# A change to a kernel

A Trainium2 kernel in Tile. Each change is traced through the code before it is run; then its result is given, and at the end why.

## The inputs

The reference program's inputs, by name, type and shape:

~~~text
x: float32 [1875, 256]
src: int32 [31875]
dst: int32 [31875]
edge_attr_32: float32 [31875, 32]
edge_type_8: int32 [31875]
edge_weight: float32 [31875]
L0_gnn_W1: float32 [4, 256, 256]
L0_gnn_b1: float32 [4, 256]
L0_gnn_W2: float32 [4, 256, 256]
L0_gnn_b2: float32 [4, 256]
L0_gnn_eW: float32 [4, 32, 256]
L0_gnn_eb: float32 [4, 256]
L0_gnn_eps: float32 [4]
L0_gnn_gamma: float32 [4, 256]
L0_gnn_beta: float32 [4, 256]
L0_ffn_attention_mask: float32 [8, 1, 1, 256]
L0_ffn_wr: float32 [256, 1]
L0_ffn_br: float32 [1]
L0_ffn_w1: float32 [256, 1024]
L0_ffn_b1: float32 [1024]
L0_ffn_w2: float32 [1024, 256]
L0_ffn_b2: float32 [256]
L1_gnn_W: float32 [8, 256, 256]
L1_gnn_attn_src: float32 [8, 32]
L1_gnn_attn_dst: float32 [8, 32]
L1_ffn_gate_w: float32 [256, 8]
L1_ffn_gate_b: float32 [8]
L1_ffn_w1: float32 [8, 256, 1024]
L1_ffn_b1: float32 [8, 1024]
L1_ffn_w2: float32 [8, 1024, 256]
L1_ffn_b2: float32 [8, 256]
L2_gnn_W1: float32 [256, 256]
L2_gnn_b1: float32 [256]
L2_gnn_W2: float32 [256, 256]
L2_gnn_b2: float32 [256]
L2_ffn_Wr: float32 [256, 8]
L2_ffn_br: float32 [8]
L2_ffn_ln_g: float32 [8, 256]
L2_ffn_ln_b: float32 [8, 256]
L2_ffn_W1: float32 [8, 256, 1024]
L2_ffn_b1: float32 [8, 1024]
L2_ffn_W2: float32 [8, 1024, 256]
L2_ffn_b2: float32 [8, 256]
L3_gnn_W: float32 [256, 256]
L3_gnn_b: float32 [256]
L3_ffn_gate_w: float32 [256, 16]
L3_ffn_gate_b: float32 [16]
L3_ffn_w1: float32 [16, 256, 512]
L3_ffn_b1: float32 [16, 512]
L3_ffn_w2: float32 [16, 512, 256]
L3_ffn_b2: float32 [16, 256]
L3_ffn_gamma: float32 [256]
L3_ffn_beta: float32 [256]
~~~

## The kernel

This version passes the check below. Parts that the changes do not touch are left out, as marked.

~~~python
from contextlib import ExitStack
import numpy as np
import concourse.bass as bass
import concourse.tile as tile
from concourse import mybir
from concourse._compat import with_exitstack
F32 = mybir.dt.float32
I32 = mybir.dt.int32
BF16 = mybir.dt.bfloat16
AF = mybir.ActivationFunctionType
ALU = mybir.AluOpType
AX = mybir.AxisListType
PSUM = bass.MemoryType.PSUM
DRAM = bass.MemoryType.DRAM
P = 128
N = 1875
NT = 15
NP = NT * P
E = 31875
ET = 250
EP = ET * P
D = 256
KD = D // P
ED = 32
# ... lines 25 to 28 left out
CW = CH * P
EG = 10
R, H, HD = 8, 8, 32
CAP = 293
LN_EPS = 1e-5
BIG = 1e30
FMAX = 3.4028234663852886e38
WT = 18
WLAST = 12
WIN = [WT] * (NT - 1) + [WLAST]
WCOL = sum(WIN)
WG = 7
GN = 16
GT = 3
NG = NP // GN
GP = P // GN
GCOL = NG * GT
SL = 256
# ... lines 47 to 50 left out
    return bass.AP(tensor=ap.tensor, offset=ap.offset, ap=[[0, P], [1, n]])
def by_tile(ap):
    return ap.rearrange("(t p) d -> p t d", p=P)
class Net:
    def __init__(self, ctx, tc, a, out):
        self.tc, self.nc, self.a, self.out = tc, tc.nc, a, out
        self.const = ctx.enter_context(tc.tile_pool(name="const", bufs=1))
        self.dram = ctx.enter_context(tc.tile_pool(name="dram", bufs=1, space=DRAM))
        self.groups = []
        self.constants()
    def constants(self):
# ... lines 62 to 71 left out
        nc.gpsimd.iota(jp, pattern=[[1, P]], base=0, channel_multiplier=-1,
                       allow_small_or_imprecise_dtypes=True)
        self.ident = const.tile([P, P], F32, name="ident")
        nc.vector.tensor_scalar(self.ident, jp, 0.0, None, op0=ALU.is_equal)
        self.before = const.tile([P, P], F32, name="before")
        nc.vector.tensor_scalar(self.before, jp, 0.0, None, op0=ALU.is_lt)
# ... lines 78 to 87 left out
        nc.gpsimd.iota(self.pcol, pattern=[[0, 1]], base=0, channel_multiplier=1,
                       allow_small_or_imprecise_dtypes=True)
        self.rank = const.tile([P, 16], F32, name="rank")
        nc.gpsimd.iota(self.rank, pattern=[[1, 16]], base=-100, channel_multiplier=0,
                       allow_small_or_imprecise_dtypes=True)
        self.steps = const.tile([P, 64], F32, name="steps")
        nc.gpsimd.iota(self.steps, pattern=[[1, 64]], base=0, channel_multiplier=0,
                       allow_small_or_imprecise_dtypes=True)
        self.token = const.tile([P, NT], F32, name="token")
        nc.gpsimd.iota(self.token, pattern=[[P, NT]], base=0, channel_multiplier=1,
                       allow_small_or_imprecise_dtypes=True)
# ... lines 99 to 111 left out
        self.deg = const.tile([P, NT], F32, name="deg")
    def plan(self):
# ... lines 114 to 117 left out
        with tc.tile_pool(name="pl", bufs=1) as sb, tc.tile_pool(
            name="plp", bufs=2, space=PSUM
        ) as ps:
# ... lines 121 to 126 left out
            rows = sb.tile([half, 2, 5, P], F32, name="rows")
# ... lines 128 to 156 left out
            st = sb.tile([1, NT + 3], F32, name="st")
            nc.vector.tensor_copy(st, tot[0:1, :])
            n = sb.tile([1, NT], F32, name="n")
            nc.vector.tensor_tensor(n[:, 0:NT - 1], st[:, 1:NT], st[:, 0:NT - 1], ALU.subtract)
            nc.vector.tensor_scalar(n[:, NT - 1:NT], st[:, NT - 1:NT], -1.0,
                                    float(E + P * (WT - WLAST)), op0=ALU.mult, op1=ALU.add)
            most = sb.tile([1, 5], F32, name="most")
            nc.vector.tensor_reduce(most[:, 0:1], n, AX.X, ALU.max)
            nc.vector.tensor_scalar(most[:, 0:1], most[:, 0:1], float(P * WT), None, op0=ALU.is_le)
            nc.vector.tensor_scalar(most[:, 1:4], st[:, NT:NT + 3], 0.5, None, op0=ALU.is_lt)
# ... lines 167 to 169 left out
            nc.vector.tensor_scalar(self.starts[:, 0:NT - 1], st[:, 0:NT - 1], float(EP - P * WT),
                                    None, op0=ALU.min)
            nc.vector.tensor_scalar(self.starts[:, NT - 1:NT], st[:, NT - 1:NT],
                                    float(EP - P * WLAST), None, op0=ALU.min)
    def windows(self):
        nc, tc, a = self.nc, self.tc, self.a
        one = self.wpool
        i32 = {n: one.tile([P, WCOL], I32, name=f"w_{n}") for n in ("src", "tsrc")}
        self.wsrc, self.wtsrc = i32["src"], i32["tsrc"]
        self.wdst = one.tile([P, WCOL], F32, name="w_dst")
        self.wtype = one.tile([P, WCOL], F32, name="w_type")
        self.wwt = one.tile([P, WCOL], F32, name="w_wt")
        self.wfirst = one.tile([P, WCOL], F32, name="w_first")
        self.wlast = one.tile([P, WCOL], F32, name="w_last")
        self.iota = one.tile([P, P], F32, name="iota")
        nc.gpsimd.iota(self.iota, pattern=[[1, P]], base=0, channel_multiplier=0,
                       allow_small_or_imprecise_dtypes=True)
        with tc.tile_pool(name="wn", bufs=1) as sb, tc.tile_pool(
            name="wnp", bufs=3, space=PSUM
        ) as ps:
            first = sb.tile([P, NT, WT], F32, name="firstnode")
            nc.gpsimd.iota(first, pattern=[[P, NT], [0, WT]], base=0, channel_multiplier=0,
                           allow_small_or_imprecise_dtypes=True)
            first = first.rearrange("p t j -> p (t j)")
            groups = [list(range(g, min(g + WG, NT))) for g in range(0, NT, WG)]
            starts = []
            for t in range(NT):
                starts.append(nc.values_load(
                    self.starts[0:1, t:t + 1], engines=[mybir.EngineType.SP], min_val=0,
                    max_val=EP - P * WIN[t],
                    skip_runtime_bounds_check_because="counts of edges, held to the range"))
            for ts in groups:
                n = sum(WIN[t] for t in ts)
                c0 = ts[0] * WT
                w = sb.tile([n, 7, P], F32, name=f"rows{ts[0]}")
                for t in ts:
                    r = (t - ts[0]) * WT
                    nc.sync.dma_start(
                        w[r:r + WIN[t], 0:5, :],
                        self.lin[:, bass.ds(starts[t], P * WIN[t])].rearrange(
# ... lines 210 to 215 left out
                cs = slice(c0, c0 + n)
                for i, out in enumerate((self.wsrc, self.wtsrc, self.wdst, self.wtype, self.wwt,
                                         self.wfirst, self.wlast)):
                    pt = ps.tile([P, n], F32, name="wcol")
                    nc.tensor.transpose(pt, w[:, i, :], self.ident[:n, :n])
                    if i == 2:
                        nc.vector.tensor_tensor(out[:, cs], pt, first[:, cs], ALU.subtract)
# ... lines 223 to 226 left out
    def group_rows(self, one, sb, ps):
        nc = self.nc
        self.grow = one.tile([P, GCOL], F32, name="g_row")
        self.gcol = one.tile([P, GCOL], F32, name="g_col")
        self.gwt = one.tile([P, GCOL], F32, name="g_wt")
        less = sb.tile([P, NT, GP], F32, name="g_less")
        for j in range(GP):
            lt = sb.tile([P, WCOL], F32, name="g_lt", bufs=2)
            nc.vector.tensor_scalar(lt, self.wdst, float(j * GN), None, op0=ALU.is_lt)
            n = (NT - 1) * WT
            nc.vector.tensor_reduce(less[:, :NT - 1, j:j + 1],
                                    lt[:, :n].rearrange("p (t j) -> p t j", j=WT), AX.X, ALU.add)
            nc.vector.tensor_reduce(less[:, NT - 1, j:j + 1], lt[:, n:], AX.X, ALU.add)
        pc = ps.tile([P, 2, GN * NT], F32, name="padj").rearrange("p i n -> p (i n)")[:, :NG]
        nc.tensor.matmul(pc, self.ones, less.rearrange("p t g -> p (t g)"), start=True, stop=True)
        at = sb.tile([1, NT, GP], F32, name="g_at")
        nc.vector.tensor_copy(at, self.starts[0:1, 0:NT, None].to_broadcast([1, NT, GP]))
        nc.vector.tensor_tensor(at, at, pc[0:1, :].rearrange("p (t g) -> p t g", g=GP), ALU.add)
        start = one.tile([1, NG], I32, name="g_start")
        nc.vector.tensor_scalar(start, at.rearrange("p t g -> p (t g)"), float(EP - GT * P), None,
                                op0=ALU.min)
        self.grows = []
        step = NG // 3
        n = step * GT
        for q in range(3):
            w = one.tile([n, 3, P], F32, name=f"g_rows{q}")
            for g in range(step):
                v = nc.values_load(start[0:1, q * step + g:q * step + g + 1],
                                   engines=[mybir.EngineType.SP], min_val=0, max_val=EP - GT * P,
                                   skip_runtime_bounds_check_because="counts of edges, held to the range")
                self.later(nc.sync.dma_start(
                    w[g * GT:(g + 1) * GT, :, :],
                    self.lin[0:5:2, bass.ds(v, GT * P)].rearrange("i (u p) -> u i p", p=P)))
            self.grows.append(w)
    def group_columns(self, q, sb, ps):
        nc = self.nc
        n = NG // 3 * GT
        w = self.grows[q]
        first = sb.tile([P, NG // 3, GT], F32, name="g_first")
        self.later(nc.gpsimd.iota(first, pattern=[[GN, NG // 3], [0, GT]], base=q * GN * (NG // 3),
                                  channel_multiplier=0, allow_small_or_imprecise_dtypes=True))
        cs = slice(q * n, (q + 1) * n)
        src = sb.tile([P, n], I32, name="g_src")
        high = sb.tile([P, n], I32, name="g_high")
        highf = sb.tile([P, n], F32, name="g_highf")
        for i in range(3):
            pt = ps.tile([P, 2, GN * NT], F32, name="padj").rearrange("p i n -> p (i n)")[:, :n]
            nc.tensor.transpose(pt, w[:, i, :], self.ident[:n, :n])
            if i == 0:
                nc.vector.tensor_copy(src, pt)
                nc.vector.tensor_scalar(high, src, P.bit_length() - 1, None,
                                        op0=ALU.logical_shift_right)
                nc.vector.tensor_copy(highf, high)
                nc.vector.scalar_tensor_tensor(self.grow[:, cs], highf, -float(P), pt,
                                               op0=ALU.mult, op1=ALU.add)
            elif i == 1:
                nc.vector.tensor_tensor(self.gcol[:, cs], pt, first.rearrange("p g u -> p (g u)"),
                                        ALU.subtract)
                nc.vector.scalar_tensor_tensor(self.gcol[:, cs], self.gcol[:, cs], float(NT),
# ... lines 286 to 321 stand in the diff
            self.layer0_ffn()
            self.fast_layer1_gnn()
            self.layer1_ffn()
            self.degrees()
            self.fast_layer2_gnn()
            self.layer2_ffn()
            self.fast_layer3_gnn()
            self.layer3_ffn()
        self.store()
    def slow(self):
        self.first_edges()
        self.prepare_experts()
        self.layer0_gnn()
        self.layer0_ffn()
        self.layer1_gnn()
        self.layer1_ffn()
        self.layer2_gnn()
        self.layer2_ffn()
# ... lines 340 to 346 left out
    def member(self, out, c, weighted=False):
        nc = self.nc
        if weighted:
            nc.vector.tensor_scalar(out, self.iota, self.wdst[:, c:c + 1], self.wwt[:, c:c + 1],
                                    op0=ALU.is_equal, op1=ALU.mult)
        else:
            nc.vector.tensor_scalar(out, self.iota, self.wdst[:, c:c + 1], None, op0=ALU.is_equal)
    def norm_rows(self, out, x, sb):
        nc = self.nc
        st = sb.tile([P, 6], F32, name="n_st")
        mv = sb.tile([P, 2], F32, name="n_mv")
        nc.vector.bn_stats(st, x)
        nc.vector.bn_aggr(mv, st)
        ve = sb.tile([P, 1], F32, name="n_ve")
        nc.vector.tensor_scalar(ve, mv[:, 1:2], LN_EPS, None, op0=ALU.add)
        rs = sb.tile([P, 1], F32, name="n_rs")
        self.rsqrt(rs, ve, sb)
        nc.vector.tensor_scalar(out, x, mv[:, 0:1], rs, op0=ALU.subtract, op1=ALU.mult)
    def turned(self, out, x, ps, tag="mm"):
        nc = self.nc
        t = ps.tile([P, KD, P], F32, name=tag)
        for c in range(KD):
            nc.tensor.transpose(t[:, c, :], x[:, c * P:(c + 1) * P], self.ident)
        nc.scalar.copy(out, t)
    def fast_layer0_gnn(self):
        nc, tc, a = self.nc, self.tc, self.a
        with ExitStack() as ctx:
            one = ctx.enter_context(tc.tile_pool(name="q1", bufs=1))
            wp = ctx.enter_context(tc.tile_pool(name="qw", bufs=2))
            y = one.tile([P, NT, D], F32, name="y")
            self.adj = self.dram.tile([NT, P, NT, P], F32, name="adj")
            self.wide = one.tile([P, GN * NT], F32, name="wide")
            nc.gpsimd.iota(self.wide, pattern=[[1, GN * NT]], base=0, channel_multiplier=0,
                           allow_small_or_imprecise_dtypes=True)
            h = one.tile([P, NT, D], F32, name="hres")
            tables = [self.dram.tile([NP, D], F32, name=f"qt{l}") for l in range(4)]
            ebs = []
            for l in range(4):
                ebs.append(self.vector_row(one, a["L0_gnn_eb"][l], f"eb{l}"))
            with tc.tile_pool(name="qn", bufs=1) as sb:
                self.layernorm(y, self.x, sb)
                t0 = sb.tile([P, NT, D], F32, name="tab0")
                nc.vector.tensor_tensor(t0, y, ebs[0][:, None, :].to_broadcast([P, NT, D]),
                                        ALU.add)
                nc.sync.dma_start(by_tile(tables[0]), t0)
            starts = self.windows()
            w = self.gine_weights(0, wp)
# ... lines 394 to 401 stand in the diff
                "mm": ctx.enter_context(tc.tile_pool(name="qx", bufs=1, space=PSUM)),
                "ad": ctx.enter_context(tc.tile_pool(name="qd", bufs=1, space=PSUM)),
                "st": ctx.enter_context(tc.tile_pool(name="qt", bufs=1)),
# ... lines 405 to 418 stand in the diff
        w = {
            "w1": self.weight(wp, a["L0_gnn_W1"][l], "w1"),
            "w2": self.weight(wp, a["L0_gnn_W2"][l], "w2"),
            "b1": self.vector_col(wp, a["L0_gnn_b1"][l], D, "b1"),
            "b2": self.vector_row(wp, a["L0_gnn_b2"][l], "b2"),
            "eps": self.vector_row(wp, a["L0_gnn_eps"][l:l + 1], "eps", 1),
            "gam": self.vector_row(wp, a["L0_gnn_gamma"][nxt], "gam"),
            "bet": self.vector_row(wp, a["L0_gnn_beta"][nxt], "bet"),
        }
        nc.vector.tensor_scalar(w["eps"], w["eps"], 1.0, None, op0=ALU.add)
        ew = wp.tile([P, D], F32, name="ew")
        for i in range(4):
# ... lines 431 to 515 stand in the diff
        width = D + H
        table = self.dram.tile([R * NP, width], F32, name="rq_h")
        with ExitStack() as ctx:
            keep = ctx.enter_context(tc.tile_pool(name="rq0", bufs=1))
            adst = keep.tile([P, NT, R, H], F32, name="adst")
            with ExitStack() as c2:
                one = c2.enter_context(tc.tile_pool(name="rq1", bufs=1))
                sb = c2.enter_context(tc.tile_pool(name="rq2", bufs=2))
                ps = c2.enter_context(tc.tile_pool(name="rqp", bufs=2, space=PSUM))
                att = one.tile([P, KD, 2 * H], F32, name="att")
                nc.vector.memset(att, 0.0)
                for i, n in enumerate(("L1_gnn_attn_src", "L1_gnn_attn_dst")):
                    for h in range(H):
                        q = (h % 4) * HD
                        nc.sync.dma_start(att[q:q + HD, h // 4, i * H + h:i * H + h + 1],
                                          a[n][h:h + 1, :].rearrange("o d -> d o"))
                xl = one.tile([P, NT, D], F32, name="xl")
                self.layernorm(xl, self.x, one)
                xT = one.tile([P, KD, NP], F32, name="xT")
                self.transposed(xT, xl, ps)
                for r in range(R):
# ... lines 537 to 540 left out
                    for c in range(KD):
                        pa = ps.tile([P, 2 * H], F32, name="pa")
                        for kc in range(KD):
                            nc.tensor.matmul(pa, w[:, kc, c * P:(c + 1) * P], att[:, kc, :],
                                             start=kc == 0, stop=kc == KD - 1)
                        nc.vector.tensor_copy(wx[:, c, D:], pa)
                    hr = sb.tile([P, NT, width], F32, name="hr")
                    for t in range(NT):
# ... lines 549 to 552 left out
                        nc.scalar.copy(hr[:, t, :], p[:, :width])
                        nc.vector.tensor_copy(adst[:, t, r, :], p[:, width:])
                    nc.sync.dma_start(by_tile(table[r * NP:(r + 1) * NP, :]), hr)
            with ExitStack() as c2:
                one = c2.enter_context(tc.tile_pool(name="rq3", bufs=1))
                hot = one.tile([P, WCOL, R], F32, name="typehot")
                nc.vector.tensor_tensor(
                    hot, self.iota[:, None, :R].to_broadcast([P, WCOL, R]),
                    self.wtype[:, :, None].to_broadcast([P, WCOL, R]), ALU.is_equal)
# ... lines 562 to 567 left out
                pools = {
                    "g": c2.enter_context(tc.tile_pool(name="rqg", bufs=4)),
                    "k": c2.enter_context(tc.tile_pool(name="rqk", bufs=3)),
                    "s": c2.enter_context(tc.tile_pool(name="rqs", bufs=2)),
                    "o": c2.enter_context(tc.tile_pool(name="rqo", bufs=1)),
                    "b": c2.enter_context(tc.tile_pool(name="rqb", bufs=2)),
                    "pt": c2.enter_context(tc.tile_pool(name="rqt", bufs=2, space=PSUM)),
                    "pz": c2.enter_context(tc.tile_pool(name="rqz", bufs=2, space=PSUM)),
                    "pm": c2.enter_context(tc.tile_pool(name="rqm", bufs=1, space=PSUM)),
                    "pa": c2.enter_context(tc.tile_pool(name="rqa", bufs=2, space=PSUM)),
                }
                stage = {}
                for t in range(NT + 2):
# ... lines 581 to 584 left out
                    if 0 <= t - 2 < NT:
                        self.attention_sums(stage.pop(t - 2), pools)
                    if 0 <= t - 1 < NT:
                        self.attention_weights(stage[t - 1], pools)
    def in_three(self, out, x, rest):
        nc = self.nc
        nc.scalar.copy(out[0], x)
        nc.vector.tensor_tensor(rest[0], x, out[0], ALU.subtract)
        nc.scalar.copy(out[1], rest[0])
        nc.vector.tensor_tensor(rest[1], rest[0], out[1], ALU.subtract)
        nc.scalar.copy(out[2], rest[1])
    def attention_edges(self, t, table, ad3, hot, pools):
        nc = self.nc
        n = WIN[t]
        c0 = t * WT
        sb = pools["b"]
        g = pools["g"].tile([P, n, D + H], F32, name="g")
        for j in range(n):
            self.gather(g[:, j, :], table, self.wtsrc[:, c0 + j:c0 + j + 1])
        s16 = pools["k"].tile([P, n, P], BF16, name="s16")
        nc.vector.tensor_tensor(s16, self.iota[:, None, :].to_broadcast([P, n, P]),
                                self.wdst[:, c0:c0 + n, None].to_broadcast([P, n, P]), ALU.is_equal)
        row = pools["o"].tile([P, n * P], F32, name="dstrow")
        nc.sync.dma_start(row, self.lin[2:3, bass.ds(self.wstarts[t], n * P)].to_broadcast([P, n * P]))
        sT = pools["s"].tile([P, n, P], BF16, name="sT")
        nc.vector.tensor_scalar(sT.rearrange("p j e -> p (j e)"), row, self.token[:, t:t + 1], None,
                                op0=ALU.is_equal)
        z = pools["o"].tile([P, n, R * H], F32, name="z")
        for j0 in range(0, n, 8):
            k = min(8, n - j0)
            pz = pools["pz"].tile([P, k, R * H], F32, name="pz")
            for j in range(k):
                for i in range(3):
                    nc.tensor.matmul(pz[:, j, :], sT[:, j0 + j, :], ad3[:, i, t, :], start=i == 0,
                                     stop=i == 2)
            nc.vector.tensor_tensor(
                z[:, j0:j0 + k, :].rearrange("p j (r h) -> p (j r) h", h=H),
                pz.rearrange("p j (r h) -> p (j r) h", h=H),
                hot[:, c0 + j0:c0 + j0 + k, :].rearrange("p j r -> p (j r)")[:, :, None]
                .to_broadcast([P, k * R, H]), ALU.mult)
# ... lines 625 to 627 left out
        for j0 in range(0, n, 16):
# ... lines 629 to 631 left out
            nc.scalar.copy(fb, self.wfirst[:, c0 + j0:c0 + j0 + k, None].to_broadcast([P, k, H]))
            pt = pools["pt"].tile([P, P], F32, name="pt")
            nc.tensor.transpose(pt[:q], fb.rearrange("p j h -> p (j h)"), self.ident)
# ... lines 635 to 643 left out
        sb, ps = pools["b"], pools["pt"]
# ... lines 645 to 669 left out
        sb = pools["b"]
# ... lines 671 to 697 left out
    def attention_sums(self, a, pools):
# ... lines 699 to 701 left out
        sb = pools["b"]
        acc = pools["pa"].tile([P, D + H], F32, name="acc")
# ... lines 704 to 713 left out
    def adjacency_tiles(self, pool):
        out = []
        for t in range(NT):
            at = pool.tile([P, NT, P], F32, name=f"adj{t}")
# ... lines 718 to 722 left out
    def fast_gcn(self, pre, x, adj, wb, done):
        nc, tc = self.nc, self.tc
        with ExitStack() as ctx:
# ... lines 726 to 738 left out
            for t in range(NT):
                acc = ps.tile([P, D], F32, name="acc")
# ... lines 741 to 749 left out
    def fast_layer2_gnn(self):
        nc, tc, a = self.nc, self.tc, self.a
        with tc.tile_pool(name="q2a", bufs=1) as ap, tc.tile_pool(name="q2", bufs=1) as one:
            ws = [self.gcn_weights(one, i, a[f"L2_gnn_W{i}"], a[f"L2_gnn_b{i}"]) for i in (1, 2)]
            adj = self.adjacency_tiles(ap)
# ... lines 755 to 771 left out
    def fast_layer3_gnn(self):
        nc, tc, a = self.nc, self.tc, self.a
        with tc.tile_pool(name="q3a", bufs=1) as ap, tc.tile_pool(name="q3", bufs=1) as one:
            ws = self.gcn_weights(one, 3, a["L3_gnn_W"], a["L3_gnn_b"])
            adj = self.adjacency_tiles(ap)
# ... lines 777 to 785 left out
    def first_edges(self):
        nc = self.nc
        self.put = self.const.tile([P, ET], I32, name="put")
        with self.tc.tile_pool(name="fe", bufs=3) as sb, self.tc.tile_pool(
            name="fep", bufs=3, space=PSUM
        ) as ps, self.tc.tile_pool(name="fe1", bufs=1) as one:
# ... lines 792 to 798 left out
            later = one.tile([P, ET], F32, name="later")
# ... lines 800 to 810 left out
    def gather(self, out, table, at):
        self.nc.gpsimd.indirect_dma_start(
            out=out, out_offset=None, in_=table,
            in_offset=bass.IndirectOffsetOnAxis(ap=at, axis=0))
# ... lines 815 to 837 left out
    def tables(self, name, width):
# ... lines 839 to 845 left out
    def rsqrt(self, out, v, sb):
        nc = self.nc
        shape = list(v.shape)
        sd = sb.tile(shape, F32, name="rs_sd")
        nc.scalar.activation(sd, v, AF.Sqrt)
        r = sb.tile(shape, F32, name="rs_r")
        nc.vector.reciprocal(r, sd)
        q = sb.tile(shape, F32, name="rs_q")
        nc.vector.tensor_tensor(q, r, r, ALU.mult)
        nc.vector.tensor_tensor(q, q, v, ALU.mult)
        nc.vector.tensor_scalar(q, q, -0.5, 1.5, op0=ALU.mult, op1=ALU.add)
        nc.vector.tensor_tensor(out, r, q, ALU.mult)
    def layernorm(self, out, x, sb):
        nc = self.nc
        st = sb.tile([P, NT, 6], F32, name="ln_st")
        mv = sb.tile([P, NT, 2], F32, name="ln_mv")
# ... lines 862 to 864 left out
        ve = sb.tile([P, NT], F32, name="ln_ve")
        nc.vector.tensor_scalar(ve, mv[:, :, 1], LN_EPS, None, op0=ALU.add)
        rs = sb.tile([P, NT], F32, name="ln_rs")
# ... lines 868 to 875 left out
    def transposed(self, out, x, ps, rows=NP):
# ... lines 877 to 889 left out
    def vector_row(self, sb, ap, name, n=D):
# ... lines 891 to 902 left out
    def added_up(self, out, tabs, sb, width, first=None):
# ... lines 904 to 911 left out
    def gine(self, l, y, out, skip):
        nc, tc, a = self.nc, self.tc, self.a
        width = D + 1 if l == 0 else D
# ... lines 915 to 917 left out
        with ExitStack() as ctx:
            one = ctx.enter_context(tc.tile_pool(name=f"gi{l}", bufs=1))
            ea = ctx.enter_context(tc.tile_pool(name=f"gea{l}", bufs=2))
# ... lines 921 to 923 left out
            ew = one.tile([ED + 1, D], F32, name="ew")
            nc.sync.dma_start(ew[0:ED, :], a["L0_gnn_eW"][l])
            nc.sync.dma_start(ew[ED:ED + 1, :], a["L0_gnn_eb"][l:l + 1, :])
            for k in range(ET):
                if k % EG == 0:
                    at = ea.tile([ED + 1, EG * P], F32, name="at")
# ... lines 930 to 942 left out
        with ExitStack() as ctx:
# ... lines 944 to 946 left out
            w1 = self.weight(one, a["L0_gnn_W1"][l], "w1")
            w2 = self.weight(one, a["L0_gnn_W2"][l], "w2")
            b1 = self.vector_col(one, a["L0_gnn_b1"][l], D, "b1")
            b2 = self.vector_row(one, a["L0_gnn_b2"][l], "b2")
            eps = self.vector_row(one, a["L0_gnn_eps"][l:l + 1], "eps", 1)
# ... lines 952 to 960 left out
            uT = one.tile([P, KD, NP], F32, name="uT")
            for c in range(NCH):
                for m in range(KD):
                    p1 = ps.tile([P, CW], F32, name="p1")
# ... lines 965 to 968 left out
                    nc.scalar.activation(uT[:, m, c * CW:(c + 1) * CW], p1, AF.Relu,
                                         bias=b1[:, m:m + 1])
            for t in range(NT):
                p2 = ps.tile([P, D], F32, name="p2")
# ... lines 973 to 979 left out
    def spread(self, k, m, width, tabs, sb, ps, weighted=False):
        nc = self.nc
        t = self.dst_row(k, ps)
        s = sb.tile([P, P], F32, name="same")
        col = self.dstf[:, k:k + 1]
# ... lines 985 to 988 left out
        po = ps.tile([P, width], F32, name="sums")
# ... lines 990 to 995 left out
        with tc.tile_pool(name="l0", bufs=1) as one:
# ... lines 997 to 1013 left out
    def ffn_block(self, pools, xT, w1, w2, b1, fc, act, chunk, done):
        nc = self.nc
        sb, ps, po = pools
        cols = slice(chunk * CW, (chunk + 1) * CW)
        hT = sb.tile([P, fc, CW], F32, name="hidT")
        for m in range(fc):
            p1 = ps.tile([P, CW], F32, name="hid")
# ... lines 1021 to 1024 left out
        for i in range(CH):
            p2 = po.tile([P, D], F32, name="out")
# ... lines 1027 to 1050 left out
    def first_max(self, hot, top, v, sb):
# ... lines 1052 to 1058 left out
        at = sb.tile([P, NT], F32, name="fm_at")
# ... lines 1060 to 1083 left out
    def layer0_ffn(self):
        nc, tc, a = self.nc, self.tc, self.a
        keep = N // 2 - 1
        with ExitStack() as ctx:
# ... lines 1088 to 1091 left out
            w1 = self.weight(one, a["L0_ffn_w1"], "w1")
            w2 = self.weight(one, a["L0_ffn_w2"], "w2")
            b1 = self.vector_col(one, a["L0_ffn_b1"], 4 * D, "b1")
            b2 = self.vector_row(one, a["L0_ffn_b2"], "b2")
            br = self.vector_row(one, a["L0_ffn_br"], "br", 1)
            wr = self.weight(one, a["L0_ffn_wr"], "wr")
            hid = ctx.enter_context(tc.tile_pool(name="f0h", bufs=2))
            with tc.tile_pool(name="f0a", bufs=1) as sb, tc.tile_pool(
                name="f0p", bufs=2, space=PSUM
            ) as ps:
# ... lines 1102 to 1105 left out
                row = sb.tile([P, NP], F32, name="row")
# ... lines 1107 to 1117 left out
                at = sb.tile([P, N], F32, name="at")
# ... lines 1119 to 1139 left out
            def done(t, p):
# ... lines 1141 to 1147 left out
    def layer1_ffn(self):
# ... lines 1149 to 1153 left out
        with ExitStack() as ctx:
            one = ctx.enter_context(tc.tile_pool(name="f1", bufs=1))
            gate = one.tile([P, NT], F32, name="gate")
            slot = one.tile([P, NT], I32, name="slot")
# ... lines 1158 to 1271 left out
        self.later(nc.gpsimd.iota(own, pattern=[[P, n], [0, 2]], base=2 * NP, channel_multiplier=1,
                                  allow_small_or_imprecise_dtypes=True))
        nc.vector.memset(own[:, :, 0:1], 0.0)
        slots = self.dram.tile([n * P + 2 * P, D + 2], F32, name=f"{name}_slots")
        to = by_tile(slots[0:n * P, :])
# ... lines 1277 to 1294 left out
        tiles = most_tiles(en)
        shape = [P, NT, en]
        both = sb.tile(shape, F32, name="both")
# ... lines 1298 to 1302 left out
        total = ps.tile(shape, F32, name="total")
# ... lines 1304 to 1331 left out
        at = sb.tile(shape, F32, name="at")
# ... lines 1333 to 1359 left out
    def few_experts(self, pre, act, en, f, expert, filled, slots, outs, small, acc, w1n, w2n,
# ... lines 1361 to 1365 left out
        with ExitStack() as ctx:
# ... lines 1367 to 1370 left out
            po = ctx.enter_context(tc.tile_pool(name=f"{pre}r", bufs=3, space=PSUM))
# ... lines 1372 to 1377 left out
                w1 = wp.tile([P, KD, f], F32, name="w1")
# ... lines 1379 to 1382 left out
                w2 = wp.tile([P, fc, D], F32, name="w2")
# ... lines 1384 to 1417 left out
                    s = sb.tile([P, 2, D], F32, name="sum", bufs=6)
# ... lines 1419 to 1424 left out
        b2 = sb.tile([en, D], F32, name="b2")
# ... lines 1426 to 1434 left out
    def prepare_experts(self):
        self.room1 = self.slot_rows1()
        with self.tc.tile_pool(name="pe", bufs=1) as sb:
            self.room2 = self.slot_rows("f2", R, sb)
            self.room3 = self.slot_rows("f3", 16, sb)
            self.small2 = self.small_columns("f2", R, [("L2_ffn_b1", 4 * D), ("L2_ffn_ln_g", D),
                                                       ("L2_ffn_ln_b", D)], sb)
            self.small3 = self.small_columns("f3", 16, [("L3_ffn_b1", 2 * D)], sb)
# ... lines 1443 to 1446 left out
            rows = one.tile([P, NT, 2, D + 2], F32, name="rows")
# ... lines 1448 to 1483 left out
            rows = one.tile([P, NT, 2, D + 2], F32, name="rows")
# ... lines 1485 to 1521 left out
        width = D + H
        ha = self.dram.tile([R * NP, D], F32, name="rg_h")
        at = self.dram.tile([R * NP, 2 * H], F32, name="rg_a")
        am = self.dram.tile([NP, H], F32, name="rg_m")
        maxs = self.tables("rg_mx", H)
        sums = self.tables("rg_s", width)
# ... lines 1528 to 1547 left out
                    pa = ps.tile([P, 2 * H], F32, name="pa")
# ... lines 1549 to 1621 left out
        row = ps.tile([P, H, P], F32, name="srow")
# ... lines 1623 to 1636 left out
        with self.tc.tile_pool(name="dg", bufs=1) as sb:
# ... lines 1638 to 1682 left out
        with tc.tile_pool(name="g2", bufs=1) as one:
# ... lines 1684 to 1694 left out
        with tc.tile_pool(name="g3", bufs=1) as one:
# ... lines 1696 to 1715 left out
    def edges(v):
        v = np.asarray(v)
        return np.ascontiguousarray(v.reshape(ET, P).T)
    a = {k: np.ascontiguousarray(v) for k, v in inputs.items()}
    a.pop("L0_ffn_attention_mask")
    more = EP - E
# ... lines 1722 to 1744 left out
~~~

## The check

Each version is built for the chip and then run in the instruction-level simulator with its race detector on. The run must end, and the outputs must be finite and agree with the reference within bounds. A version can fail by a data race, a semaphore race, a deadlock, NaN or inf, wrong values, a read of memory that it has not written, or a refusal by the build. The simulator fills memory that was never written with NaN and refuses most reads of bytes that still belong to an earlier tile. Tile gives a tile its slot at its first write; tiles of one tag take their slots in the order in which the code first writes them, while other ready work may be reordered; a deadlock over slots is found when the kernel is built.

## Change 1, to the kernel above

~~~diff
--- before.py
+++ after.py
@@ -286,36 +286,57 @@
                                                highf, op0=ALU.mult, op1=ALU.add)
             else:
                 nc.vector.tensor_copy(self.gwt[:, cs], pt)
-    def adjacency(self, pair, pools):
-        nc = self.nc
-        t, q = divmod(2 * pair, GP)
-        if q == 0:
-            self.adj_stage = pools["st"].tile([P, NT, P], F32, name="adj")
-        pa = pools["ad"].tile([P, 2, GN * NT], F32, name="padj")
-        for i in range(2):
-            for u in range(GT):
-                c = (2 * pair + i) * GT + u
-                row = pools["r"].tile([P, P], F32, name="row")
-                nc.vector.tensor_scalar(row, self.iota, self.grow[:, c:c + 1], None,
-                                        op0=ALU.is_equal)
-                col = pools["c"].tile([P, GN * NT], F32, name="col")
-                nc.vector.tensor_scalar(col, self.wide, self.gcol[:, c:c + 1], self.gwt[:, c:c + 1],
-                                        op0=ALU.is_equal, op1=ALU.mult)
-                nc.tensor.matmul(pa[:, i, :], row, col, start=u == 0, stop=u == GT - 1)
-        nc.scalar.copy(
-            self.adj_stage[:, :, q * GN:(q + 2) * GN].rearrange("p a (i n) -> p i n a", i=2),
-            pa.rearrange("p i (n a) -> p i n a", a=NT))
-        if q == GP - 2:
-            nc.sync.dma_start(self.adj[t], self.adj_stage)
+    def adjacency(self, pools):
+        nc, pin = self.nc, self.later
+        for pair in range(NG // 2):
+            t, q = divmod(2 * pair, GP)
+            if q == 0:
+                self.adj_stage = pools["st"].tile([P, NT, P], F32, name="adj")
+            pa = pools["ad"].tile([P, 2, GN * NT], F32, name="padj")
+            for i in range(2):
+                for u in range(GT):
+                    c = (2 * pair + i) * GT + u
+                    row = pools["r"].tile([P, P], F32, name="row")
+                    pin(nc.vector.tensor_scalar(row, self.iota, self.grow[:, c:c + 1], None,
+                                                op0=ALU.is_equal))
+                    col = pools["c"].tile([P, GN * NT], F32, name="col")
+                    pin(nc.vector.tensor_scalar(col, self.wide, self.gcol[:, c:c + 1],
+                                                self.gwt[:, c:c + 1], op0=ALU.is_equal,
+                                                op1=ALU.mult))
+                    yield "rows"
+                    pin(nc.tensor.matmul(pa[:, i, :], row, col, start=u == 0, stop=u == GT - 1))
+                    if u < GT - 1 or i == 0:
+                        yield "sum"
+            pin(nc.scalar.copy(
+                self.adj_stage[:, :, q * GN:(q + 2) * GN].rearrange("p a (i n) -> p i n a", i=2),
+                pa.rearrange("p i (n a) -> p i n a", a=NT)))
+            if q == GP - 2:
+                nc.sync.dma_start(self.adj[t], self.adj_stage)
+            yield "pair"
     def window_attrs(self, one, starts):
         nc = self.nc
-        self.attr = one.tile([P, NT, -(-WT // 4), P], F32, name="w_attr")
+        self.attr = one.tile([P, NT, 4, P], F32, name="w_attr")
+        self.tail = one.tile([P, -(-NT // 4), 2, P], F32, name="w_tail")
         for t in range(NT):
-            v = self.a["edge_attr_32"][:, bass.ds(starts[t], P * WIN[t])].rearrange(
-                "d (j p) -> d j p", p=P)
+            n = WIN[t]
+            v = self.a["edge_attr_32"][:, bass.ds(starts[t], P * n)]
             for i in range(4):
-                k = -(-(WIN[t] - i) // 4)
-                nc.sync.dma_start(self.attr[i * ED:(i + 1) * ED, t, 0:k, :], v[:, i:WIN[t]:4, :])
+                rows = self.attr[i * ED:(i + 1) * ED, t]
+                us = 2 if n >= 10 + 2 * i else 1
+                if n >= 16:
+                    nc.sync.dma_start(
+                        rows.rearrange("d (u v) p -> d u (v p)", u=2),
+                        v[:, :16 * P].rearrange("d (u i n) -> d i u n", u=2, i=4)[:, i])
+                else:
+                    for u in range(us):
+                        o = (8 * u + 2 * i) * P
+                        nc.sync.dma_start(rows[:, 2 * u:2 * u + 2].rearrange("d v p -> d (v p)"),
+                                          v[:, o:o + 2 * P])
+            if n > 16:
+                i = t % 4
+                nc.sync.dma_start(
+                    self.tail[i * ED:(i + 1) * ED, t // 4].rearrange("d v p -> d (v p)"),
+                    v[:, 16 * P:18 * P])
     def fast(self):
         with self.tc.tile_pool(name="win", bufs=1) as self.wpool:
             self.fast_layer0_gnn()
@@ -394,8 +415,8 @@
             pools = {
                 "g": ctx.enter_context(tc.tile_pool(name="qg", bufs=10)),
                 "m": ctx.enter_context(tc.tile_pool(name="qm", bufs=4)),
-                "s": ctx.enter_context(tc.tile_pool(name="qs", bufs=18)),
-                "r": ctx.enter_context(tc.tile_pool(name="qr", bufs=6)),
+                "s": ctx.enter_context(tc.tile_pool(name="qs", bufs=6)),
+                "r": ctx.enter_context(tc.tile_pool(name="qr", bufs=4)),
                 "e": ctx.enter_context(tc.tile_pool(name="qe", bufs=2)),
                 "pe": ctx.enter_context(tc.tile_pool(name="qp", bufs=1, space=PSUM)),
                 "pa": ctx.enter_context(tc.tile_pool(name="qa", bufs=2, space=PSUM)),
@@ -405,14 +426,10 @@
                 "c": ctx.enter_context(tc.tile_pool(name="qc", bufs=4)),
             }
             self.window_attrs(one, starts)
-            self.pairs = 0
             with tc.tile_pool(name="gc", bufs=1) as sb:
                 self.group_rows(one, sb, pools["ad"])
             pools["gc"] = ctx.enter_context(tc.tile_pool(name="gk", bufs=1))
-            for l in range(4):
-                self.fast_gine(l, y, h, tables, ebs, w, pools)
-                if l < 3:
-                    w = self.gine_weights(l + 1, wp)
+            self.fast_gine(y, h, tables, ebs, w, wp, pools)
     def gine_weights(self, l, wp):
         nc, a = self.nc, self.a
         nxt = (l + 1) % 4
@@ -431,85 +448,155 @@
             nc.sync.dma_start(ew[i * ED:(i + 1) * ED, :], a["L0_gnn_eW"][l])
         w["ew"] = ew
         return w
-    def fast_gine(self, l, y, h, tables, ebs, w, pools):
-        nc = self.nc
-        width = D + 1 if l == 0 else D
-        ew = w["ew"]
-        for t in range(NT):
-            if l == 1 and t == 3:
-                self.prepare_experts()
+    def fast_gine(self, y, h, tables, ebs, w, wp, pools):
+        nc, pin = self.nc, self.later
+        AHEAD, GATHERS = 4, 8
+        items = []
+        for l in range(4):
+            for t in range(NT):
+                items += [(l, t, k) for k in range(WIN[t] // 2)]
+        total = len(items)
+        ws = {0: w}
+        gs, pes, ms, ss, accs = {}, {}, {}, {}, {}
+        def gather(q):
+            l, t, k = items[q]
+            gs[q] = pools["g"].tile([P, 2, D], F32, name="g")
+            for v in range(2):
+                c = t * WT + 2 * k + v
+                self.gather(gs[q][:, v, :], tables[l], self.wsrc[:, c:c + 1])
+        def edges(q):
+            l, t, k = items[q]
+            i = k % 4 if k < 8 else t % 4
+            rows = slice(i * ED, (i + 1) * ED)
+            at = self.attr[rows, t, k // 4 * 2:] if k < 8 else self.tail[rows, t // 4]
+            pes[q] = pools["pe"].tile([P, 2, D], F32, name=f"pe{q % 4}")
+            for v in range(2):
+                pin(nc.tensor.matmul(pes[q][:, v, :], at[:, v, :], ws[l]["ew"][rows, :],
+                                     start=True, stop=True))
+        def members(q):
+            l, t, k = items[q]
+            c = t * WT + 2 * k
+            ss[q] = pools["s"].tile([P, 2, P], F32, name="s")
+            pin(nc.vector.tensor_tensor(
+                ss[q], self.iota[:, None, :].to_broadcast([P, 2, P]),
+                self.wdst[:, c:c + 2, None].to_broadcast([P, 2, P]), ALU.is_equal))
+        def messages(q):
+            l, t, k = items[q]
+            g = gs.pop(q)
+            m = pools["m"].tile([P, 2, D + 1 if l == 0 else D], F32, name="m")
+            pin(nc.vector.tensor_tensor(g, g, pes.pop(q), ALU.add))
+            pin(nc.scalar.activation(m[:, :, :D], g, AF.Relu))
+            if l == 0:
+                c = t * WT + 2 * k
+                pin(nc.scalar.copy(m[:, :, D:], self.wwt[:, c:c + 2, None]))
+            ms[q] = m
+        def sums(q):
+            l, t, k = items[q]
+            if k == 0:
+                accs[t] = pools["pa"].tile([P, D + 1 if l == 0 else D], F32, name="acc")
+            m, s = ms.pop(q), ss.pop(q)
+            end = k == WIN[t] // 2 - 1
+            for v in range(2):
+                pin(nc.tensor.matmul(accs[t], s[:, v, :], m[:, v, :], start=k == v == 0,
+                                     stop=end and v == 1))
+            return end
+        adj = self.adjacency(pools)
+        state = {"g": 0, "units": 0, "at": "pair"}
+        def advance():
+            state["at"] = next(adj, None)
+            state["units"] += 1
+        def gathers(to, layer):
+            while state["g"] < min(to, total) and items[state["g"]][0] <= layer:
+                gather(state["g"])
+                state["g"] += 1
+        gathers(GATHERS, 0)
+        for q in range(AHEAD):
+            edges(q)
+        members(0)
+        messages(0)
+        node = None
+        for q, (l, t, k) in enumerate(items):
             slot = l * NT + t
-            if slot in (5, 10, 15):
-                self.group_columns(slot // 5 - 1, pools["gc"], pools["ad"])
-            while self.pairs * (4 * NT - 9) < (slot - 8) * (NG // 2):
-                self.adjacency(self.pairs, pools)
-                self.pairs += 1
-            acc = pools["pa"].tile([P, width], F32, name="acc")
-            done = 0
-            for u in range(0, WIN[t], 8):
-                tiles = list(range(u, min(u + 8, WIN[t])))
-                pes, gs = {}, {}
-                for j in tiles:
-                    i, v = j % 4, (j - u) // 4
-                    if v == 0:
-                        gs[i] = pools["g"].tile([P, 2, D], F32, name="g")
-                        pes[i] = pools["pe"].tile([P, 2, D], F32, name=f"pe{i}")
-                    self.gather(gs[i][:, v, :], tables[l], self.wsrc[:, t * WT + j:t * WT + j + 1])
-                    nc.tensor.matmul(pes[i][:, v, :], self.attr[i * ED:(i + 1) * ED, t, j // 4, :],
-                                     ew[i * ED:(i + 1) * ED, :], start=True, stop=True)
-                for i in sorted(gs):
-                    js = [j for j in tiles if j % 4 == i]
-                    k = len(js)
-                    m = pools["m"].tile([P, 2, width], F32, name="m")
-                    nc.vector.tensor_tensor(gs[i][:, :k, :], gs[i][:, :k, :], pes[i][:, :k, :],
-                                            ALU.add)
-                    nc.scalar.activation(m[:, :k, :D], gs[i][:, :k, :], AF.Relu)
-                    if l == 0:
-                        c = t * WT + js[0]
-                        nc.vector.tensor_copy(m[:, :k, D:], self.wwt[:, c:c + 4 * k - 3:4, None])
-                    for v, j in enumerate(js):
-                        c = t * WT + j
-                        s = pools["s"].tile([P, P], F32, name="s")
-                        self.member(s, c)
-                        nc.tensor.matmul(acc, s, m[:, v, :], start=done == 0,
-                                         stop=done == WIN[t] - 1)
-                        done += 1
-            self.fast_gine_node(l, t, acc, y, h, tables, ebs, w, pools)
+            if k == 0:
+                if t == 2 and l < 3:
+                    ws[l + 1] = self.gine_weights(l + 1, wp)
+                if slot == NT + 3:
+                    self.prepare_experts()
+                if slot in (5, 10, 15):
+                    while state["at"] != "pair":
+                        advance()
+                    self.group_columns(slot // 5 - 1, pools["gc"], pools["ad"])
+            if q + AHEAD < total:
+                edges(q + AHEAD)
+            end = sums(q)
+            if end and t == NT - 1:
+                for _ in self.fast_gine_node(l, t, accs.pop(t), y, h, tables, ebs, ws[l], pools):
+                    pass
+            elif node is not None:
+                node = next(node, None) and node
+            if end and t < NT - 1:
+                node = self.fast_gine_node(l, t, accs.pop(t), y, h, tables, ebs, ws[l], pools)
+                next(node)
+            gathers(q + 1 + GATHERS, l if not (end and t == NT - 1) else l + 1)
+            while state["units"] * (total - 110) < (q - 90) * 2 * NG * GT and state["at"]:
+                advance()
+            if q + 1 < total:
+                members(q + 1)
+                messages(q + 1)
+        while state["at"]:
+            advance()
     def fast_gine_node(self, l, t, acc, y, h, tables, ebs, w, pools):
-        nc = self.nc
+        nc, pin = self.nc, self.later
         sb, ps = pools["e"], pools["mm"]
+        yield True
         if l == 0:
-            nc.vector.tensor_scalar(self.deg[:, t:t + 1], acc[:, D:D + 1], 1.0, None, op0=ALU.add)
+            pin(nc.vector.tensor_scalar(self.deg[:, t:t + 1], acc[:, D:D + 1], 1.0, None,
+                                        op0=ALU.add))
         z = sb.tile([P, D], F32, name="z")
-        nc.vector.scalar_tensor_tensor(z, y[:, t, :], w["eps"], acc[:, :D], op0=ALU.mult,
-                                       op1=ALU.add)
+        pin(nc.vector.scalar_tensor_tensor(z, y[:, t, :], w["eps"], acc[:, :D], op0=ALU.mult,
+                                           op1=ALU.add))
         zT = sb.tile([P, KD, P], F32, name="zT")
-        self.turned(zT, z, ps)
+        pz = ps.tile([P, KD, P], F32, name="mm")
+        for c in range(KD):
+            pin(nc.tensor.transpose(pz[:, c, :], z[:, c * P:(c + 1) * P], self.ident))
+        pin(nc.scalar.copy(zT, pz))
+        if l:
+            skip = sb.tile([P, D], F32, name="skip")
+            pin(nc.vector.tensor_tensor(skip, h[:, t, :], w["b2"], ALU.add))
+        yield True
         p1 = ps.tile([P, KD, P], F32, name="mm")
         uT = sb.tile([P, KD, P], F32, name="uT")
         for m in range(KD):
             for kc in range(KD):
-                nc.tensor.matmul(p1[:, m, :], w["w1"][:, kc, m * P:(m + 1) * P], zT[:, kc, :],
-                                 start=kc == 0, stop=kc == KD - 1)
-            nc.scalar.activation(uT[:, m, :], p1[:, m, :], AF.Relu, bias=w["b1"][:, m:m + 1])
+                pin(nc.tensor.matmul(p1[:, m, :], w["w1"][:, kc, m * P:(m + 1) * P], zT[:, kc, :],
+                                     start=kc == 0, stop=kc == KD - 1))
+            pin(nc.scalar.activation(uT[:, m, :], p1[:, m, :], AF.Relu, bias=w["b1"][:, m:m + 1]))
+        yield True
         p2 = ps.tile([P, KD, P], F32, name="mm")
         p2 = p2.rearrange("p c n -> p (c n)")
         for kc in range(KD):
-            nc.tensor.matmul(p2, uT[:, kc, :], w["w2"][:, kc, :], start=kc == 0, stop=kc == KD - 1)
-        if l:
-            skip = sb.tile([P, D], F32, name="skip")
-            nc.vector.tensor_tensor(skip, h[:, t, :], w["b2"], ALU.add)
-        nc.vector.tensor_tensor(h[:, t, :], skip if l else w["b2"], p2, ALU.add)
+            pin(nc.tensor.matmul(p2, uT[:, kc, :], w["w2"][:, kc, :], start=kc == 0,
+                                 stop=kc == KD - 1))
+        x = h[:, t, :]
+        pin(nc.vector.tensor_tensor(x, skip if l else w["b2"], p2, ALU.add))
+        st = sb.tile([P, 6], F32, name="n_st")
+        mv = sb.tile([P, 2], F32, name="n_mv")
+        pin(nc.vector.bn_stats(st, x))
+        pin(nc.vector.bn_aggr(mv, st))
+        ve = sb.tile([P, 1], F32, name="n_ve")
+        pin(nc.vector.tensor_scalar(ve, mv[:, 1:2], LN_EPS, None, op0=ALU.add))
+        rs = sb.tile([P, 1], F32, name="n_rs")
+        self.rsqrt(rs, ve, sb)
         o = y[:, t, :]
-        self.norm_rows(o, h[:, t, :], sb)
-        nc.vector.tensor_tensor(o, o, w["gam"], ALU.mult)
-        nc.vector.tensor_tensor(o, o, w["bet"], ALU.add)
-        nc.scalar.activation(o, o, AF.Relu)
+        pin(nc.vector.scalar_tensor_tensor(o, x, mv[:, 0:1], w["gam"], op0=ALU.subtract,
+                                           op1=ALU.mult))
+        pin(nc.vector.scalar_tensor_tensor(o, o, rs, w["bet"], op0=ALU.mult, op1=ALU.add))
+        pin(nc.scalar.activation(o, o, AF.Relu))
         if l == 3:
-            nc.vector.tensor_tensor(self.x[:, t, :], self.x[:, t, :], o, ALU.add)
+            pin(nc.vector.tensor_tensor(self.x[:, t, :], self.x[:, t, :], o, ALU.add))
         else:
             row = sb.tile([P, D], F32, name="row")
-            nc.vector.tensor_tensor(row, o, ebs[l + 1], ALU.add)
+            pin(nc.vector.tensor_tensor(row, o, ebs[l + 1], ALU.add))
             nc.sync.dma_start(tables[l + 1][t * P:(t + 1) * P, :], row)
     def fast_layer1_gnn(self):
         nc, tc, a = self.nc, self.tc, self.a
~~~

### Trace

1. Hunks in order.
- `adjacency` becomes a generator; tags `row`, `col`, `padj`, `adj` unchanged; instructions go through `self.later`.
- `window_attrs`: `attr` is [P,15,4,P]; new `tail` is [P,4,2,P]; new DMA layout.
- Pools: `qs` 18→6 slots with tiles now [P,2,P]; `qr` 6→4.
- One `fast_gine` call over items (l,t,k), with edges 4 ahead, gathers 8 ahead, weights of l+1 loaded at t==2.
- `fast_gine_node` becomes a generator with three yields, and the norm is inlined.

2. Attribute layout. For n=18, `(u i n)` over 2048 columns gives n=256, so column = u·1024+i·256+n. Block i, slot 2u+v holds window tile 8u+2i+v. `edges` for k<8 takes i=k%4 and slot k//4·2+v, which is tile 8(k//4)+2(k%4)+v = 2k+v. This matches `c = t * WT + 2 * k + v`. For k=8, `tail[rows, t // 4]` with i=t%4 is what the DMA wrote, tiles 16 and 17; `ew` holds the same weights in all four blocks. For t=14, n=12: `us` is 2 for i=0,1 and 1 for i=2,3. Items k=0..5 read u=1 only at k=4,5, that is i=0,1. Offsets reach (8+2)·128+256=1536=12·128. Every read slot is written and in bounds.

3. Counts. A layer has 14·9+6=132 items, so total=528. Slot s<14 starts at q=9s; slot 14 at 126; slot 15 at 132.

4. Space. `attr` plus `tail` is 30720+4096 bytes against 38400 before. `qs` is 6 KiB against 9 KiB. PSUM: pe0..pe3 are 2048 bytes each, 4 banks; `acc` 2, `mm` 1, `padj` 1 (1920 bytes); 8 banks as before. `prepare_experts` at slot 18 has lines of its helpers left out, and it sits where it sat, with the same pools open.

5. Tags `pe{q % 4}`, one slot each. `edges(q+4)` needs the slot of `pes[q]`, read by `messages(q)`, issued in the previous trip (or the prologue for q=0). Row tile and tag are no longer tied: at q=9, i=0 while the tag is pe1. Can two row tiles write one bank together? Both matmuls of an item use the same `rows`. The next user of the bank is a new tile behind the VectorE add that read the old one, so the hazard that the Trainium skill's page "PSUM — Partial Sum Buffer" names for different row tiles does not arise. Both matmuls have `start=True, stop=True`; clearing bits leaves data intact.

6. Gathers at a layer boundary. Tag `g` has 10 slots; after `gathers(q+9)`, tiles q+1..q+8 are live, 8 of 10. `gathers` holds back layer l+1 until `end and t == NT - 1`. At q=131, node 14 is run whole before `gathers(140, 1)`. Node 13 was created at q=125 and advanced at q=126, 127 and 128; the last piece writes `tables[1]` rows at q=128. All 15 row blocks are traced before the first gather. `messages(132)` then finds `gs[132]`.

7. Generator pacing. `node = next(node, None) and node` yields True twice, then None. A new node arrives 9 (or 6) trips later, after the old one finished. `acc` of t is read at the first trip of t+1, and `acc` of t+2 needs that slot 8 trips later. `start=k == v == 0` chains to k==0 and v==0; `stop` falls on the last matmul.

8. Weights. `ws[l+1]` is loaded at t=2 of layer l, well before `edges` reaches layer l+1 at q=128. `wp` has 2 slots; `ws[l+1]` takes the slot of `ws[l-1]`, whose last readers (node 14 of l-1) were traced at the end of that layer. `ws[l]` stays live in the other slot.

9. Adjacency pacing. A pair yields 6 "rows", 5 "sum" (i=0: three; i=1: two) and one "pair": 12 units, 60 pairs, 720 = 2·120·3. The test is units·418 < (q−90)·720. It first holds at q=91, after `group_columns(0)` at q=45 and `group_columns(1)` at q=90. At q=131: 41·720/418=70.6, so 71 units, mid-pair 5. At q=132, `while state["at"] != "pair"` advances to 72 before `group_columns(2)` takes `padj`, so no open `pa` blocks the single slot. Third 1 (groups 40+, pair 20) is read at unit 240, about q=230; third 2 later still. At q=508 the bound is 720, which gives units=720 with state "pair". At q=509 one more advance returns None and the loop stops. No `!= "pair"` loop runs after that. The groups in `pa` are sequential: i=0 stops before i=1 starts, and interleaved matmuls go to other banks.

10. `self.later` is the ordering tool; its body is left out. All pinned instructions were traced in an order where each slot's releaser precedes the next first write (steps 5–9), so edges pointing backward in trace order form no cycle.

11. Unpinned `rsqrt` work. It writes `rs_sd`, `rs_r`, `rs_q` and `n_rs` from `ve`, and is read by the pinned last `scalar_tensor_tensor`. Its tags have 2 slots, and earlier readers come first in trace order. Data dependencies order it.

12. Norm arithmetic. Before: ((x−mean)·rs)·gam+bet. After: ((x−mean)·gam)·rs+bet, the same up to rounding. `o` is y[:,t], last read by `z` in the first piece of the same node. `skip` reads h[:,t] before `x` overwrites it, and is bound in the generator across yields.

13. New operands. `nc.scalar.copy(m[:, :, D:], self.wwt[:, c:c + 2, None])` is [P,2,1] fp32, SBUF to SBUF, with adjacent columns matching tiles 2k and 2k+1. It follows the Relu on ScalarE into disjoint columns. `members` has two SBUF inputs starting at partition 0, broadcast in the form `s16` uses, with out shape [P,2,P]. The `scalar_tensor_tensor` inputs and pointer scalars all start at partition 0. `g + pes` takes one PSUM input. DMA rearranges: `rows` [32,4,128] splits to [32,2,256], with contiguous (v p); the source indexed `[:, i]` is [32,2,256] at the dynamic offset, in the manner of the earlier slice of `v`.

14. Same-bank access in `p1`. The ScalarE read of m=0 and the matmuls of m=1 share one tile's bank; Tile serialises such pairs within a tensor. With pins, the matmul for m=1 follows the activation in trace order, which agrees with that serialisation. `acc` is read twice by VectorE only. `s` needs 2 live of 6, `m` 2 of 4, and `row` and `col` 1 of 4.

15. Weighing. No step reached a fault in indices, slots, accumulation flags or pacing. The riskiest new access is the layer l+1 gather from `tables[l + 1]`, closed by the layer guard in `gathers` together with the full run of node 14. Next is the shared `padj` slot, closed by `while state["at"] != "pair"`. Residual risk lies in the unseen `self.later` and in register use of the dynamic DMAs. The forecast is a pass.

Verdict before the run: it passes the check (chance of passing: 72 in 100).

### Result

The version passed the check.

## Why change 1 passed

A near version failed with a data race:

~~~text
PsumBankConflict: PSUM bank conflict (core 0): PE WRITE(pe0_1241) and the earlier PE WRITE(pe0_1241) both use PSUM bank 0, partitions 0-31, and nothing orders them: the earlier instruction is PE instruction #58 and engine PE is only synchronized with PE instructions through #43. PSUM collision: two Tensor Engine matmuls from different row tiles (stationary operands at SBUF partitions 0 and 32, tiling mode 32x128) write the same PSUM bank quadrant (partitions 0-127 and 0-127) without ordering. The PE array runs different row tiles of one tiling mode concurrently; on trn2 this is NRT error 1004 (PSUM_COLLISION) at 4 or more fp32 columns per matmul and silently wrong sums at 1-2 columns.
[cut]
~~~

From that version to this one (the hunks that bear on the fault; 2 others are left out):

~~~diff
--- before.py
+++ after.py
@@ -316,11 +316,26 @@
     def window_attrs(self, one, starts):
         nc = self.nc
-        self.attr = one.tile([P, NT, -(-WT // 4), P], F32, name="w_attr")
+        self.attr = one.tile([P, NT, 4, P], F32, name="w_attr")
+        self.tail = one.tile([P, -(-NT // 4), 2, P], F32, name="w_tail")
         for t in range(NT):
-            v = self.a["edge_attr_32"][:, bass.ds(starts[t], P * WIN[t])].rearrange(
-                "d (j p) -> d j p", p=P)
+            n = WIN[t]
+            v = self.a["edge_attr_32"][:, bass.ds(starts[t], P * n)]
             for i in range(4):
-                k = -(-(WIN[t] - i) // 4)
-                nc.sync.dma_start(self.attr[i * ED:(i + 1) * ED, t, 0:k, :], v[:, i:WIN[t]:4, :])
+                rows = self.attr[i * ED:(i + 1) * ED, t]
+                us = 2 if n >= 10 + 2 * i else 1
+                if n >= 16:
+                    nc.sync.dma_start(
+                        rows.rearrange("d (u v) p -> d u (v p)", u=2),
+                        v[:, :16 * P].rearrange("d (u i n) -> d i u n", u=2, i=4)[:, i])
+                else:
+                    for u in range(us):
+                        o = (8 * u + 2 * i) * P
+                        nc.sync.dma_start(rows[:, 2 * u:2 * u + 2].rearrange("d v p -> d (v p)"),
+                                          v[:, o:o + 2 * P])
+            if n > 16:
+                i = t % 4
+                nc.sync.dma_start(
+                    self.tail[i * ED:(i + 1) * ED, t // 4].rearrange("d v p -> d (v p)"),
+                    v[:, 16 * P:18 * P])
     def fast(self):
         with self.tc.tile_pool(name="win", bufs=1) as self.wpool:
@@ -440,35 +455,32 @@
         for l in range(4):
             for t in range(NT):
-                for u in range(0, WIN[t], 8):
-                    n = min(8, WIN[t] - u)
-                    if n == 8:
-                        js = [(u + i, u + i + 4) for i in range(4)]
-                    else:
-                        js = [(u + i, u + i + 1) for i in range(0, n, 2)]
-                    items += [(l, t, j) for j in js]
+                items += [(l, t, k) for k in range(WIN[t] // 2)]
         total = len(items)
         ws = {0: w}
         gs, pes, ms, ss, accs = {}, {}, {}, {}, {}
         def gather(q):
-            l, t, js = items[q]
+            l, t, k = items[q]
             gs[q] = pools["g"].tile([P, 2, D], F32, name="g")
-            for v, j in enumerate(js):
-                self.gather(gs[q][:, v, :], tables[l], self.wsrc[:, t * WT + j:t * WT + j + 1])
+            for v in range(2):
+                c = t * WT + 2 * k + v
+                self.gather(gs[q][:, v, :], tables[l], self.wsrc[:, c:c + 1])
         def edges(q):
-            l, t, js = items[q]
+            l, t, k = items[q]
+            i = k % 4 if k < 8 else t % 4
+            rows = slice(i * ED, (i + 1) * ED)
+            at = self.attr[rows, t, k // 4 * 2:] if k < 8 else self.tail[rows, t // 4]
             pes[q] = pools["pe"].tile([P, 2, D], F32, name=f"pe{q % 4}")
-            for v, j in enumerate(js):
-                i = j % 4
-                pin(nc.tensor.matmul(pes[q][:, v, :], self.attr[i * ED:(i + 1) * ED, t, j // 4, :],
-                                     ws[l]["ew"][i * ED:(i + 1) * ED, :], start=True, stop=True))
+            for v in range(2):
+                pin(nc.tensor.matmul(pes[q][:, v, :], at[:, v, :], ws[l]["ew"][rows, :],
+                                     start=True, stop=True))
         def members(q):
-            l, t, js = items[q]
-            c, step = t * WT + js[0], js[1] - js[0]
+            l, t, k = items[q]
+            c = t * WT + 2 * k
             ss[q] = pools["s"].tile([P, 2, P], F32, name="s")
             pin(nc.vector.tensor_tensor(
                 ss[q], self.iota[:, None, :].to_broadcast([P, 2, P]),
-                self.wdst[:, c:c + step + 1:step, None].to_broadcast([P, 2, P]), ALU.is_equal))
+                self.wdst[:, c:c + 2, None].to_broadcast([P, 2, P]), ALU.is_equal))
         def messages(q):
-            l, t, js = items[q]
+            l, t, k = items[q]
             g = gs.pop(q)
             m = pools["m"].tile([P, 2, D + 1 if l == 0 else D], F32, name="m")
~~~

The weakest place is the pair of matmuls that `edges` writes into one tile `pes[q]`, [P,2,D] fp32, 2048 bytes per partition, one bank. The deciding rule is on the Trainium skill's page "PSUM — Partial Sum Buffer", and the message agrees: two TensorE writes from different row tiles of one tiling mode into one bank × quadrant collide unless synchronised.

In the near version, `i = j % 4` was computed per matmul, and a short group was paired as `(u + i, u + i + 1)`. For n=18, u=16 gives (16,17): blocks 0 and 1, SBUF partitions 0 and 32, as the message names. It is item q=8 (four pairs at u=0, four at u=8), tag `pe0`, so likely `pe0_1241`. The body of `pin` is left out; both matmuls were pinned, and the message reports that nothing ordered them.

Here `rows = slice(i * ED, (i + 1) * ED)` is computed once per item, so both matmuls use one row tile. `window_attrs` supports this by placing tiles 2k and 2k+1 in one block, and tiles 16 and 17 in `self.tail`. A tag does change row tile between items (pe0: block 0 at q=8, block 3 at q=12), but the new tile waits for the VectorE add that read the old one. The original kernel was protected by `name=f"pe{i}"`, one tag per row tile. A chip run: not run.

The trace in hindsight. Step 5 decided it: "Both matmuls of an item use the same `rows`", with the bank's next user behind the VectorE add; step 2 confirmed the layout. Step 15 named other accesses as riskiest, not this one.

Step 7 is false at "`acc` of t+2 needs that slot 8 trips later": for t < 14, `acc` of t is read at q=9t+9 after `sums`, and `acc` of t+2 is first written at q=9t+18, 9 trips later (6 after t=13). Step 14 overcounts twice, without harm: `acc` is read twice only when `l == 0` and once in the other layers, and `sums(q)` pops `s` and `m` before `members(q + 1)` and `messages(q + 1)` make the next, so in the order of the code one of each is live, not two.

Steps 4 (`prepare_experts`) and 10 (`self.later`) rested on left-out lines. The pass settles both for the build and the simulator, along with register use of the dynamic DMAs.

To carry over. When a change regroups K=32 matmuls into shared PSUM tiles, check for every group, the short tail groups included, that all matmuls into one bank × quadrant take their operands from the same start partition, or that a wait or an explicit drain stands between them.
